# A change to a kernel

A Trainium2 kernel in raw Bass. Each change is traced through the code before it is run; then its result is given, and at the end why.

## The inputs

From the reference program:

~~~python
kernel_name = 'mk_rec_standalone_d1_rec_r8_21c91a'
~~~

The reference program's inputs, by name, type and shape:

~~~text
r_dense: float32 [512, 13]
r_sparse_idx: int32 [512, 26]
L0_rec_emb_tables: float32 [26, 12500, 64]
L0_rec_dw1: float32 [13, 64]
L0_rec_db1: float32 [64]
L0_rec_dw2: float32 [64, 64]
L0_rec_db2: float32 [64]
L0_rec_ow1: float32 [2079, 512]
L0_rec_ob1: float32 [512]
L0_rec_ow2: float32 [512, 256]
L0_rec_ob2: float32 [256]
L0_rec_ow3: float32 [256, 128]
L0_rec_ob3: float32 [128]
L0_rec_ow4: float32 [128, 1]
L0_rec_ob4: float32 [1]
~~~

## The kernel

This version passes the check below.

~~~python
from contextlib import ExitStack
import concourse.bass as bass
from concourse import mybir
B = 512
NF = 26
V = 12500
D = 64
ND = 13
NE = NF + 1
H1, H2, H3 = 512, 256, 128
P = 128
TILES = B // P
LAST = TILES - 1
FIELD_CHUNKS = NF // 2
QUAD = 32
GROUPS = [(0, 4), (4, 8), (8, 12), (12, 13)]
NG = len(GROUPS)
SLOTS = 7
QUAD_SLOTS = [6, 6, 7, 7]
PLACES = 4 * SLOTS
DENSE_PLACE = SLOTS - 1
IDLE_PLACE = 2 * SLOTS - 1
EVEN_PLACE = 2 * SLOTS
ODD_PLACES = [0, 1, 2, 3, 7, 8, 9, 10, 4, 5, 11, 12, 27]
ONES_ROW = PLACES
CHUNKS = FIELD_CHUNKS + SLOTS
W_GROUP = 4
W_GROUPS = CHUNKS // W_GROUP
BANK_FROM = [0, P // 2, P]
EARLY = LAST * P
PACE = 256
Z1_STEPS = [(0, 1), (1, 2), (2, 4)]
K1 = H1 // P
LAYER2_STEPS = [[(0, 0)], [(0, 1), (1, 0), (1, 1)], [(0, 2), (0, 3), (1, 2), (1, 3)]]
DENSE_X, DENSE_W1, DENSE_W2, DENSE_B1, DENSE_B2 = 0, B, B + D, B + 2 * D, B + 2 * D + 1
DENSE_COLS = B + 2 * D + 2
IDENT, OW2, OW3 = 0, P, P + 4 * H2
OW4 = OW3 + 2 * H3
OB2, OB3, OB4 = OW4 + 1, OW4 + 3, OW4 + 4
SMALL_COLS = OW4 + 5
F32 = mybir.dt.float32
I32 = mybir.dt.int32
ACT = mybir.ActivationFunctionType
ALU = mybir.AluOpType
def place(field):
    return EVEN_PLACE + field // 2 if field % 2 == 0 else ODD_PLACES[field // 2]
def build(nc, idx, tables, dense_pack, small_pack, w1, out):
    with ExitStack() as ctx:
        def sb(name, shape, dt=F32):
            return ctx.enter_context(nc.sbuf_tensor(name, shape, dt))
        def ps(name, shape):
            return ctx.enter_context(nc.psum_tensor(name, shape, F32))
        def sem(name):
            return ctx.enter_context(nc.semaphore(name))
        idx_raw = sb("idx_raw", [P, TILES, NF], I32)
        idx_wrap = sb("idx_wrap", [P, TILES, NF], I32)
        idx_pos = sb("idx_pos", [P, TILES, NF], I32)
        table_base = sb("table_base", [P, TILES, NF], I32)
        rows = sb("rows", [P, TILES, NF], I32)
        gathered = sb("gathered", [P, TILES, NF, D])
        pace = sb("pace", [P, TILES * NF, PACE], mybir.dt.uint8)
        dense_sb = sb("dense_sb", [D, DENSE_COLS])
        small = sb("small", [P, SMALL_COLS])
        dense_h = sb("dense_h", [D, B])
        dense_emb = sb("dense_emb", [D, B])
        w = sb("w", [P, CHUNKS, H1])
        emb = sb("emb", [P, B, PLACES])
        pairs = sb("pairs", [P, TILES, SLOTS, P])
        z1 = sb("z1", [P, TILES, H1])
        z1t = sb("z1t", [P, K1, B])
        z2t = sb("z2t", [P, H2 // P, B])
        z3t = sb("z3t", [P, B])
        y = sb("y", [1, B])
        ident = small[:, IDENT:IDENT + P]
        ow2 = small[:, OW2:OW2 + 4 * H2].rearrange("p (k n) -> p k n", k=4)
        ow3 = small[:, OW3:OW3 + 2 * H3].rearrange("p (k n) -> p k n", k=2)
        ow4 = small[:, OW4:OW4 + 1]
        turned = [ps(f"turned{i}", [P, 512]) for i in range(2)]
        inter = [ps(f"inter{i}", [P, 512]) for i in range(2)]
        acc = [ps(f"acc{t}", [P, H1]) for t in range(TILES)]
        dense_mm1, dense_mm2 = inter[0][0:D, :], inter[1][0:D, :]
        idx_in = sem("idx_in")
        later_idx_in = sem("later_idx_in")
        base_made = sem("base_made")
        idx_step = sem("idx_step")
        rows_ready = sem("rows_ready")
        rows_done = sem("rows_done")
        dense_in = sem("dense_in")
        small_in = sem("small_in")
        w_in = [sem(f"w_in{i}") for i in range(W_GROUPS)]
        dense_mm = sem("dense_mm")
        dense_act = sem("dense_act")
        ones_set = sem("ones_set")
        group_in = [[sem(f"group_in{t}_{g}") for g in range(NG)] for t in range(TILES)]
        group_turned = sem("group_turned")
        kept_act = sem("kept_act")
        kept_dve = sem("kept_dve")
        dense_placed = sem("dense_placed")
        inter_done = sem("inter_done")
        moved_act = sem("moved_act")
        moved_dve = sem("moved_dve")
        acc_done = sem("acc_done")
        z1_done = sem("z1_done")
        z1_turn = sem("z1_turn")
        z1t_done = sem("z1t_done")
        z2_mm = sem("z2_mm")
        z2_act = sem("z2_act")
        z2_dve = sem("z2_dve")
        z3_mm = sem("z3_mm")
        z3_act = sem("z3_act")
        y_mm = sem("y_mm")
        y_done = sem("y_done")
        y_out = sem("y_out")
        block = ctx.enter_context(nc.Block())
        def tile_of(t):
            return slice(t * P, (t + 1) * P)
        def evens(t, g):
            c0, c1 = GROUPS[g]
            return emb[:, tile_of(t), EVEN_PLACE + c0:EVEN_PLACE + c1].rearrange("p b c -> p c b")
        def odds(t, g):
            c0, c1 = GROUPS[g]
            if g == 2:
                return emb[0:D, tile_of(t), 0:2 * SLOTS].rearrange("p b (h s) -> p h s b", s=SLOTS)[:, :, 4:6, :]
            first = ODD_PLACES[c0]
            return emb[0:D, tile_of(t), first:first + c1 - c0].rearrange("p b c -> p c b")
        def turned_odds(g):
            c0, c1 = GROUPS[g]
            bank = turned[g % 2][D:P, 0:(c1 - c0) * P]
            if g == 2:
                return bank.rearrange("p (h s b) -> p h s b", h=2, s=2)
            return bank.rearrange("p (c b) -> p c b", b=P)
        def turned_all(g):
            c0, c1 = GROUPS[g]
            return turned[g % 2][:, 0:(c1 - c0) * P].rearrange("p (c b) -> p c b", b=P)
        def move(copy, t, k, quads):
            b0, b1 = BANK_FROM[k:k + 2]
            bank = inter[k]
            for j in quads:
                for q in range(4):
                    top = QUAD_SLOTS[q]
                    src = bank[QUAD * j:QUAD * j + PLACES, 0:(b1 - b0) // 4 * PLACES] \
                        .rearrange("p (n g) -> p n g", g=PLACES)[:, :, SLOTS * q:SLOTS * q + top]
                    dst = pairs[QUAD * q:QUAD * q + PLACES, t, 0:top, b0:b1] \
                        .rearrange("p s (n j) -> p n s j", j=4)[:, :, :, j]
                    last = copy(dst, src)
            return last
        def z1_bank(t, step):
            return (inter[0], inter[1], turned[0])[step] if t == LAST else acc[t]
        @block.sync
        def _(sp):
            sp.dma_start(idx_raw[:, 0:1, :], idx[:, 0:1, :]).then_inc(idx_in, 16)
            sp.dma_start(idx_raw[:, 1:TILES, :], idx[:, 1:TILES, :]).then_inc(later_idx_in, 16)
            for g in range(W_GROUPS):
                groups = slice(g * W_GROUP, (g + 1) * W_GROUP)
                sp.dma_start(w[:, groups, :], w1[:, groups, :]).then_inc(w_in[g], 16)
            sp.wait_ge(y_done, 2)
            sp.dma_start(out, y[:]).then_inc(y_out, 16)
            sp.wait_ge(y_out, 16)
        @block.gpsimd
        def _(pool):
            nc.gpsimd.iota(table_base[:], pattern=[[0, TILES], [V, NF]], base=0,
                           channel_multiplier=0).then_inc(base_made, 1)
            pool.wait_ge(rows_ready, 1)
            for t in range(TILES):
                if t == 1:
                    pool.wait_ge(rows_done, 1)
                for g, (c0, c1) in enumerate(GROUPS):
                    for s in range(2 * c0, 2 * c1):
                        pool.indirect_dma_start(
                            out=gathered[:, t, s, :], out_offset=None, in_=tables,
                            in_offset=bass.IndirectOffsetOnAxis(ap=rows[:, t, s:s + 1], axis=0),
                        ).then_inc(group_in[t][g], 16)
                        nc.gpsimd.memset(pace[:, t * NF + s, :], 0)
        @block.tensor
        def _(pe):
            pe.wait_ge(dense_in, 16)
            nc.tensor.matmul(dense_mm1, dense_sb[0:ND, DENSE_W1:DENSE_W1 + D],
                             dense_sb[0:ND, DENSE_X:DENSE_X + B], start=True, stop=True).then_inc(dense_mm, 1)
            pe.wait_ge(dense_act, 1)
            nc.tensor.matmul(dense_mm2, dense_sb[:, DENSE_W2:DENSE_W2 + D],
                             dense_h[:], start=True, stop=True).then_inc(dense_mm, 1)
            pe.wait_ge(small_in, 16)
            def turn(t, g):
                c0, c1 = GROUPS[g]
                pe.wait_ge(group_in[t][g], 2 * (c1 - c0) * 16)
                if g >= 2:
                    kept(t, g - 2)
                elif t:
                    kept(t - 1, g + 2)
                for c in range(c0, c1):
                    mm = nc.tensor.transpose(turned[g % 2][:, (c - c0) * P:(c - c0 + 1) * P],
                                             gathered[:, t, 2 * c:2 * c + 2, :].rearrange("p f d -> p (f d)"), ident)
                mm.then_inc(group_turned, 1)
            def kept(t, g):
                pe.wait_ge(kept_dve if g % 2 else kept_act, t * 2 + g // 2 + 1)
            def field_products(t, g):
                if t == 0:
                    pe.wait_ge(w_in[g], 16)
                kept(t, g)
                for c in range(*GROUPS[g]):
                    nc.tensor.matmul(acc[t][:], emb[:, tile_of(t), place(2 * c)], w[:, c, :],
                                     start=(c == 0), stop=False)
            def interactions(t, banks=(0, 1)):
                if t == 0:
                    pe.wait_ge(dense_placed, 1)
                kept(t, 2)
                kept(t, 3)
                if t:
                    moved(t - 1)
                for k in banks:
                    for b in range(BANK_FROM[k], BANK_FROM[k + 1]):
                        j, n = b % 4, (b - BANK_FROM[k]) // 4
                        mm = nc.tensor.matmul(inter[k][QUAD * j:QUAD * j + PLACES, n * PLACES:(n + 1) * PLACES],
                                              emb[0:D, t * P + b, :], emb[0:D, t * P + b, :], start=True, stop=True)
                    mm.then_inc(inter_done, 1)
            def moved(t):
                pe.wait_ge(moved_act, t + 1)
                pe.wait_ge(moved_dve, t + 1)
            def pair_product(t):
                if t == 0:
                    pe.wait_ge(w_in[W_GROUPS - 2], 16)
                    pe.wait_ge(w_in[W_GROUPS - 1], 16)
                moved(t)
                for s in range(SLOTS):
                    mm = nc.tensor.matmul(acc[t][:], pairs[:, t, s, :], w[:, FIELD_CHUNKS + s, :],
                                          start=False, stop=(s == SLOTS - 1))
                mm.then_inc(acc_done, 1)
            def z1_to_features(t, steps):
                for step, (k0, k1) in enumerate(steps):
                    pe.wait_ge(z1_done, t + step + 1)
                    bank = z1_bank(t, step)
                    for k in range(k0, k1):
                        mm = nc.tensor.transpose(bank[:, k * P:(k + 1) * P],
                                                 z1[:, t, k * P:(k + 1) * P], ident)
                    mm.then_inc(z1_turn, 1)
            def layer2(samples, done, steps, banks):
                n = samples.stop - samples.start
                for step, products in enumerate(steps):
                    pe.wait_ge(z1t_done, done + step + 1)
                    for m, k in products:
                        mm = nc.tensor.matmul(banks[m][:, 0:n], ow2[:, k, m * P:(m + 1) * P],
                                              z1t[:, k, samples], start=(k == 0), stop=(k == K1 - 1))
                        if k == K1 - 1:
                            mm.then_inc(z2_mm, 1)
            def layer3(samples, part, bank):
                n = samples.stop - samples.start
                pe.wait_ge(z2_act, part + 1)
                nc.tensor.matmul(bank[:, 0:n], ow3[:, 0, :], z2t[:, 0, samples], start=True, stop=False)
                pe.wait_ge(z2_dve, part + 1)
                nc.tensor.matmul(bank[:, 0:n], ow3[:, 1, :], z2t[:, 1, samples], start=False, stop=True) \
                  .then_inc(z3_mm, 1)
            def layer4(samples, part, bank):
                n = samples.stop - samples.start
                pe.wait_ge(z3_act, part + 1)
                nc.tensor.matmul(bank[0:1, 0:n], ow4, z3t[:, samples], start=True, stop=True).then_inc(y_mm, 1)
            early, late = slice(0, EARLY), slice(EARLY, B)
            at_once = [(0, K1)]
            for t in range(TILES):
                if t:
                    interactions(t - 1)
                turn(t, 0)
                field_products(t, 0)
                if t:
                    pair_product(t - 1)
                    z1_to_features(t - 1, at_once)
                turn(t, 1)
                if t == LAST:
                    layer2(early, LAST - 1, [[(m, k) for m in range(2) for k in range(K1)]], (acc[0], acc[1]))
                field_products(t, 1)
                if t == LAST:
                    layer3(early, 0, acc[2])
                turn(t, 2)
                if t == LAST:
                    layer4(early, 0, acc[0])
                if t < LAST:
                    field_products(t, 2)
                turn(t, 3)
                if t < LAST:
                    field_products(t, 3)
            interactions(LAST, (0,))
            field_products(LAST, 2)
            interactions(LAST, (1,))
            field_products(LAST, 3)
            pair_product(LAST)
            z1_to_features(LAST, Z1_STEPS)
            layer2(late, LAST, LAYER2_STEPS, (acc[1], acc[2]))
            layer3(late, 1, turned[1])
            layer4(late, 1, inter[0])
        @block.scalar
        def _(act):
            act.dma_start(dense_sb[:], dense_pack).then_inc(dense_in, 16)
            act.dma_start(small[:], small_pack).then_inc(small_in, 16)
            act.wait_ge(dense_in, 16)
            act.wait_ge(dense_mm, 1)
            nc.scalar.activation(dense_h[:], dense_mm1, ACT.Relu,
                                 bias=dense_sb[:, DENSE_B1:DENSE_B1 + 1]).then_inc(dense_act, 1)
            act.wait_ge(dense_mm, 2)
            nc.scalar.activation(dense_emb[:], dense_mm2, ACT.Relu,
                                 bias=dense_sb[:, DENSE_B2:DENSE_B2 + 1]).then_inc(dense_act, 1)
            act.wait_ge(small_in, 16)
            def keep(t, g):
                act.wait_ge(group_turned, t * NG + g + 1)
                nc.scalar.activation(evens(t, g), turned_all(g), ACT.Copy)
                nc.scalar.activation(odds(t, g), turned_odds(g), ACT.Copy).then_inc(kept_act, 1)
            def moves(t):
                for k in range(2):
                    act.wait_ge(inter_done, t * 2 + k + 1)
                    last = move(lambda dst, src: nc.scalar.activation(dst, src, ACT.Copy), t, k, (0, 1))
                last.then_inc(moved_act, 1)
            def z1_relu(t, steps):
                act.wait_ge(acc_done, t + 1)
                for k0, k1 in steps:
                    nc.scalar.activation(z1[:, t, k0 * P:k1 * P], acc[t][:, k0 * P:k1 * P], ACT.Relu).then_inc(z1_done, 1)
            def z2_relu(samples, part, bank):
                act.wait_ge(z2_mm, part * 2 + 1)
                nc.scalar.activation(z2t[:, 0, samples], bank[:, 0:samples.stop - samples.start], ACT.Relu,
                                     bias=small[:, OB2:OB2 + 1]).then_inc(z2_act, 1)
            def z3_relu(samples, part, bank):
                act.wait_ge(z3_mm, part + 1)
                nc.scalar.activation(z3t[:, samples], bank[:, 0:samples.stop - samples.start], ACT.Relu,
                                     bias=small[:, OB3:OB3 + 1]).then_inc(z3_act, 1)
            act.wait_ge(ones_set, 2)
            act.wait_ge(dense_act, 2)
            nc.scalar.activation(emb[0:D, :, DENSE_PLACE], dense_emb[:], ACT.Copy)
            nc.scalar.activation(pairs[0:D, :, SLOTS - 1, :], dense_emb[:].rearrange("p (t b) -> p t b", b=P),
                                 ACT.Copy).then_inc(dense_placed, 1)
            early, late = slice(0, EARLY), slice(EARLY, B)
            at_once = [(0, K1)]
            for t in range(TILES):
                keep(t, 0)
                if t:
                    moves(t - 1)
                    z1_relu(t - 1, at_once)
                if t == LAST:
                    z2_relu(early, 0, acc[0])
                    z3_relu(early, 0, acc[2])
                keep(t, 2)
            moves(LAST)
            z1_relu(LAST, Z1_STEPS)
            z2_relu(late, 1, acc[1])
            z3_relu(late, 1, turned[1])
        @block.vector
        def _(dve):
            dve.wait_ge(idx_in, 16)
            def row_numbers(n, tiles, done):
                nc.vector.tensor_scalar(idx_wrap[:, tiles, :], idx_raw[:, tiles, :], 0, V, ALU.is_lt, ALU.mult) \
                  .then_inc(idx_step, 1)
                dve.wait_ge(idx_step, n + 1)
                nc.vector.scalar_tensor_tensor(idx_pos[:, tiles, :], idx_raw[:, tiles, :], -V,
                                               idx_wrap[:, tiles, :], ALU.max, ALU.add).then_inc(idx_step, 1)
                dve.wait_ge(idx_step, n + 2)
                dve.wait_ge(base_made, 1)
                nc.vector.scalar_tensor_tensor(rows[:, tiles, :], idx_pos[:, tiles, :], V - 1,
                                               table_base[:, tiles, :], ALU.min, ALU.add).then_inc(done, 1)
            row_numbers(0, slice(0, 1), rows_ready)
            dve.wait_ge(later_idx_in, 16)
            row_numbers(2, slice(1, TILES), rows_done)
            nc.vector.memset(pairs[:], 1.0).then_inc(ones_set, 1)
            nc.vector.memset(emb[:, :, IDLE_PLACE], 0.0).then_inc(ones_set, 1)
            dve.wait_ge(small_in, 16)
            def keep(t, g):
                dve.wait_ge(group_turned, t * NG + g + 1)
                nc.vector.tensor_copy(evens(t, g), turned_all(g))
                nc.vector.tensor_copy(odds(t, g), turned_odds(g)).then_inc(kept_dve, 1)
            def moves(t):
                for k in range(2):
                    dve.wait_ge(inter_done, t * 2 + k + 1)
                    last = move(nc.vector.tensor_copy, t, k, (2, 3))
                last.then_inc(moved_dve, 1)
            def z1_features(t, steps):
                for step, (k0, k1) in enumerate(steps):
                    dve.wait_ge(z1_turn, t + step + 1)
                    nc.vector.tensor_copy(z1t[:, k0:k1, tile_of(t)],
                                          z1_bank(t, step)[:, k0 * P:k1 * P].rearrange("p (k b) -> p k b", b=P)) \
                      .then_inc(z1t_done, 1)
            def z2_relu(samples, part, bank):
                dve.wait_ge(z2_mm, part * 2 + 2)
                nc.vector.tensor_scalar(z2t[:, 1, samples], bank[:, 0:samples.stop - samples.start],
                                        small[:, OB2 + 1:OB2 + 2], 0.0, ALU.add, ALU.max).then_inc(z2_dve, 1)
            def outputs(samples, part, bank):
                dve.wait_ge(y_mm, part + 1)
                nc.vector.tensor_scalar(y[:, samples], bank[0:1, 0:samples.stop - samples.start],
                                        small[0:1, OB4:OB4 + 1], None, ALU.add).then_inc(y_done, 1)
            early, late = slice(0, EARLY), slice(EARLY, B)
            at_once = [(0, K1)]
            for t in range(TILES):
                if t:
                    moves(t - 1)
                    z1_features(t - 1, at_once)
                keep(t, 1)
                if t == LAST:
                    z2_relu(early, 0, acc[1])
                    outputs(early, 0, acc[0])
                keep(t, 3)
            moves(LAST)
            z1_features(LAST, Z1_STEPS)
            z2_relu(late, 1, acc[2])
            outputs(late, 1, inter[0])
def lay_out(inputs):
    import numpy as np
    def given(name):
        return np.asarray(inputs[name])
    ow1 = given("L0_rec_ow1")
    w1 = np.zeros((P, CHUNKS, H1), ow1.dtype)
    fields = ow1[D:NE * D].reshape(FIELD_CHUNKS, P, H1)
    w1[:, 0:FIELD_CHUNKS] = fields.transpose(1, 0, 2)
    places = [DENSE_PLACE, *(place(s) for s in range(NF))]
    for g in range(1, NE):
        q, slot = divmod(places[g], SLOTS)
        for f in range(g):
            pair = NE * D + f * NE - f * (f + 1) // 2 + g - f - 1
            w1[QUAD * q + places[f], FIELD_CHUNKS + slot] = ow1[pair]
    w1[0:D, CHUNKS - 1] = ow1[0:D]
    w1[ONES_ROW, FIELD_CHUNKS] = given("L0_rec_ob1")
    dense_pack = np.zeros((D, DENSE_COLS), ow1.dtype)
    dense_pack[0:ND, DENSE_X:DENSE_X + B] = given("r_dense").T
    dense_pack[0:ND, DENSE_W1:DENSE_W1 + D] = given("L0_rec_dw1")
    dense_pack[:, DENSE_W2:DENSE_W2 + D] = given("L0_rec_dw2")
    dense_pack[:, DENSE_B1] = given("L0_rec_db1")
    dense_pack[:, DENSE_B2] = given("L0_rec_db2")
    small = np.zeros((P, SMALL_COLS), ow1.dtype)
    small[:, IDENT:IDENT + P] = np.eye(P, dtype=ow1.dtype)
    small[:, OW2:OW2 + 4 * H2] = given("L0_rec_ow2").reshape(4, P, H2).transpose(1, 0, 2).reshape(P, -1)
    small[:, OW3:OW3 + 2 * H3] = given("L0_rec_ow3").reshape(2, P, H3).transpose(1, 0, 2).reshape(P, -1)
    small[:, OW4:OW4 + 1] = given("L0_rec_ow4")
    small[:, OB2:OB2 + 2] = given("L0_rec_ob2").reshape(2, P).T
    small[:, OB3] = given("L0_rec_ob3")
    small[0, OB4] = given("L0_rec_ob4")[0]
    idx = given("r_sparse_idx").reshape(TILES, P, NF).transpose(1, 0, 2)
    return {
        "idx": np.ascontiguousarray(idx),
        "tables": given("L0_rec_emb_tables").reshape(NF * V, D),
        "dense_pack": dense_pack,
        "small_pack": small,
        "w1": w1,
    }
def kernel(**inputs):
    import concourse.bacc as bacc
    from concourse.bass_utils import run_bass_kernel_spmd
    nc = bacc.Bacc("TRN2", target_bir_lowering=False, num_devices=1)
    arrays = lay_out(inputs)
    args = [nc.dram_tensor(name, a.shape, mybir.dt.from_np(a.dtype), kind="ExternalInput").ap()
            for name, a in arrays.items()]
    out = nc.dram_tensor("out", (1, B), F32, kind="ExternalOutput").ap()
    build(nc, *args, out)
    got = run_bass_kernel_spmd(nc, [arrays], core_ids=[0])
    return got.results[0]["out"].reshape(B, 1)
~~~

## The check

Each version is built for the chip and then run in the instruction-level simulator with its race detector on. The run must end, and the outputs must be finite and agree with the reference within bounds. A version can fail by a data race, a semaphore race, a deadlock, NaN or inf, wrong values, a read of memory that it has not written, or a refusal by the build. The simulator fills memory that was never written with NaN and refuses most reads of bytes that still belong to an earlier tile. The race detector takes semaphore waits and drains, with what follows from them, as order. Queue order serves between TensorE's matmuls and transposes, except in the row-tile case below; on another engine it does not order a compute instruction's write after an earlier compute instruction's read, whatever the distance. It also counts as data races, when nothing orders them, two engines on one PSUM bank and 32-partition quadrant, reads included; two matmuls from different row tiles of one tiling mode into one bank and quadrant; and two Pool instructions in which different Q7 cores both read or both write the same 16 partitions, the cores being counted from each operand's start partition. A wait on an engine's compute instruction covers its earlier compute instructions. Most reads of SBUF or PSUM bytes last written under another tensor's name are refused, padding included.

## Change 1, to the kernel above

~~~diff
--- before.py
+++ after.py
@@ -28,7 +28,8 @@
 W_GROUPS = CHUNKS // W_GROUP
 BANK_FROM = [0, P // 2, P]
 EARLY = LAST * P
-PACE = 256
+PACE = 192
+HOLDS = [7, 10]
 Z1_STEPS = [(0, 1), (1, 2), (2, 4)]
 K1 = H1 // P
 LAYER2_STEPS = [[(0, 0)], [(0, 1), (1, 0), (1, 1)], [(0, 2), (0, 3), (1, 2), (1, 3)]]
@@ -92,6 +93,7 @@
         dense_act = sem("dense_act")
         ones_set = sem("ones_set")
         group_in = [[sem(f"group_in{t}_{g}") for g in range(NG)] for t in range(TILES)]
+        gathers_held = sem("gathers_held")
         group_turned = sem("group_turned")
         kept_act = sem("kept_act")
         kept_dve = sem("kept_dve")
@@ -170,7 +172,10 @@
                             out=gathered[:, t, s, :], out_offset=None, in_=tables,
                             in_offset=bass.IndirectOffsetOnAxis(ap=rows[:, t, s:s + 1], axis=0),
                         ).then_inc(group_in[t][g], 16)
-                        nc.gpsimd.memset(pace[:, t * NF + s, :], 0)
+                        paced = nc.gpsimd.memset(pace[:, t * NF + s, :], 0)
+                        if t and s in HOLDS:
+                            paced.then_inc(gathers_held, 1)
+                            pool.wait_ge(inter_done, 2 * (t - 1) + HOLDS.index(s) + 1)
         @block.tensor
         def _(pe):
             pe.wait_ge(dense_in, 16)
@@ -193,26 +198,30 @@
                 mm.then_inc(group_turned, 1)
             def kept(t, g):
                 pe.wait_ge(kept_dve if g % 2 else kept_act, t * 2 + g // 2 + 1)
-            def field_products(t, g):
+                if t == LAST and g == NG - 1:
+                    pe.wait_ge(kept_act, t * 2 + 3)
+            def field_products(t, g, chunks=None):
                 if t == 0:
                     pe.wait_ge(w_in[g], 16)
                 kept(t, g)
-                for c in range(*GROUPS[g]):
+                for c in range(*(chunks or GROUPS[g])):
                     nc.tensor.matmul(acc[t][:], emb[:, tile_of(t), place(2 * c)], w[:, c, :],
                                      start=(c == 0), stop=False)
-            def interactions(t, banks=(0, 1)):
-                if t == 0:
-                    pe.wait_ge(dense_placed, 1)
-                kept(t, 2)
-                kept(t, 3)
-                if t:
-                    moved(t - 1)
-                for k in banks:
-                    for b in range(BANK_FROM[k], BANK_FROM[k + 1]):
-                        j, n = b % 4, (b - BANK_FROM[k]) // 4
-                        mm = nc.tensor.matmul(inter[k][QUAD * j:QUAD * j + PLACES, n * PLACES:(n + 1) * PLACES],
-                                              emb[0:D, t * P + b, :], emb[0:D, t * P + b, :], start=True, stop=True)
-                    mm.then_inc(inter_done, 1)
+            def interactions(t, k):
+                if k == 0:
+                    if t == 0:
+                        pe.wait_ge(dense_placed, 1)
+                    kept(t, 2)
+                    kept(t, 3)
+                    if t:
+                        moved(t - 1)
+                if t < LAST:
+                    pe.wait_ge(gathers_held, 2 * t + k + 1)
+                for b in range(BANK_FROM[k], BANK_FROM[k + 1]):
+                    j, n = b % 4, (b - BANK_FROM[k]) // 4
+                    mm = nc.tensor.matmul(inter[k][QUAD * j:QUAD * j + PLACES, n * PLACES:(n + 1) * PLACES],
+                                          emb[0:D, t * P + b, :], emb[0:D, t * P + b, :], start=True, stop=True)
+                mm.then_inc(inter_done, 1)
             def moved(t):
                 pe.wait_ge(moved_act, t + 1)
                 pe.wait_ge(moved_dve, t + 1)
@@ -257,29 +266,32 @@
             at_once = [(0, K1)]
             for t in range(TILES):
                 if t:
-                    interactions(t - 1)
+                    interactions(t - 1, 0)
                 turn(t, 0)
+                if t:
+                    interactions(t - 1, 1)
                 field_products(t, 0)
                 if t:
                     pair_product(t - 1)
                     z1_to_features(t - 1, at_once)
                 turn(t, 1)
-                if t == LAST:
-                    layer2(early, LAST - 1, [[(m, k) for m in range(2) for k in range(K1)]], (acc[0], acc[1]))
-                field_products(t, 1)
-                if t == LAST:
-                    layer3(early, 0, acc[2])
-                turn(t, 2)
-                if t == LAST:
-                    layer4(early, 0, acc[0])
                 if t < LAST:
+                    field_products(t, 1)
+                    turn(t, 2)
                     field_products(t, 2)
-                turn(t, 3)
-                if t < LAST:
+                    turn(t, 3)
                     field_products(t, 3)
-            interactions(LAST, (0,))
-            field_products(LAST, 2)
-            interactions(LAST, (1,))
+            layer2(early, LAST - 1, [[(m, k) for m in range(2) for k in range(K1)]], (acc[0], acc[1]))
+            field_products(LAST, 1)
+            layer3(early, 0, acc[2])
+            layer4(early, 0, acc[0])
+            turn(LAST, 2)
+            turn(LAST, 3)
+            c0, c1 = GROUPS[2]
+            interactions(LAST, 0)
+            field_products(LAST, 2, (c0, c0 + 2))
+            interactions(LAST, 1)
+            field_products(LAST, 2, (c0 + 2, c1))
             field_products(LAST, 3)
             pair_product(LAST)
             z1_to_features(LAST, Z1_STEPS)
@@ -302,11 +314,11 @@
                 act.wait_ge(group_turned, t * NG + g + 1)
                 nc.scalar.activation(evens(t, g), turned_all(g), ACT.Copy)
                 nc.scalar.activation(odds(t, g), turned_odds(g), ACT.Copy).then_inc(kept_act, 1)
-            def moves(t):
-                for k in range(2):
-                    act.wait_ge(inter_done, t * 2 + k + 1)
-                    last = move(lambda dst, src: nc.scalar.activation(dst, src, ACT.Copy), t, k, (0, 1))
-                last.then_inc(moved_act, 1)
+            def moves(t, k):
+                act.wait_ge(inter_done, t * 2 + k + 1)
+                last = move(lambda dst, src: nc.scalar.activation(dst, src, ACT.Copy), t, k, (0, 1))
+                if k == 1:
+                    last.then_inc(moved_act, 1)
             def z1_relu(t, steps):
                 act.wait_ge(acc_done, t + 1)
                 for k0, k1 in steps:
@@ -327,15 +339,20 @@
             early, late = slice(0, EARLY), slice(EARLY, B)
             at_once = [(0, K1)]
             for t in range(TILES):
+                if t:
+                    moves(t - 1, 0)
                 keep(t, 0)
                 if t:
-                    moves(t - 1)
+                    moves(t - 1, 1)
                     z1_relu(t - 1, at_once)
                 if t == LAST:
                     z2_relu(early, 0, acc[0])
                     z3_relu(early, 0, acc[2])
                 keep(t, 2)
-            moves(LAST)
+            act.wait_ge(group_turned, TILES * NG)
+            nc.scalar.activation(odds(LAST, NG - 1), turned_odds(NG - 1), ACT.Copy).then_inc(kept_act, 1)
+            moves(LAST, 0)
+            moves(LAST, 1)
             z1_relu(LAST, Z1_STEPS)
             z2_relu(late, 1, acc[1])
             z3_relu(late, 1, turned[1])
@@ -362,11 +379,11 @@
                 dve.wait_ge(group_turned, t * NG + g + 1)
                 nc.vector.tensor_copy(evens(t, g), turned_all(g))
                 nc.vector.tensor_copy(odds(t, g), turned_odds(g)).then_inc(kept_dve, 1)
-            def moves(t):
-                for k in range(2):
-                    dve.wait_ge(inter_done, t * 2 + k + 1)
-                    last = move(nc.vector.tensor_copy, t, k, (2, 3))
-                last.then_inc(moved_dve, 1)
+            def moves(t, k):
+                dve.wait_ge(inter_done, t * 2 + k + 1)
+                last = move(nc.vector.tensor_copy, t, k, (2, 3))
+                if k == 1:
+                    last.then_inc(moved_dve, 1)
             def z1_features(t, steps):
                 for step, (k0, k1) in enumerate(steps):
                     dve.wait_ge(z1_turn, t + step + 1)
@@ -385,14 +402,19 @@
             at_once = [(0, K1)]
             for t in range(TILES):
                 if t:
-                    moves(t - 1)
+                    moves(t - 1, 0)
+                    moves(t - 1, 1)
                     z1_features(t - 1, at_once)
                 keep(t, 1)
                 if t == LAST:
                     z2_relu(early, 0, acc[1])
                     outputs(early, 0, acc[0])
-                keep(t, 3)
-            moves(LAST)
+                if t < LAST:
+                    keep(t, 3)
+            dve.wait_ge(group_turned, TILES * NG)
+            nc.vector.tensor_copy(evens(LAST, NG - 1), turned_all(NG - 1)).then_inc(kept_dve, 1)
+            moves(LAST, 0)
+            moves(LAST, 1)
             z1_features(LAST, Z1_STEPS)
             z2_relu(late, 1, acc[2])
             outputs(late, 1, inter[0])
~~~

### Trace

1. Hunks in order.
- `PACE` 256→192 shrinks `pace`; `HOLDS = [7, 10]`.
- New semaphore `gathers_held`.
- Pool: for t ≥ 1 the memsets at s = 7 and 10 increment `gathers_held`, then Pool waits on `inter_done`.
- PE: `kept(3, 3)` gains `kept_act >= 9`; `field_products` takes a chunk range; `interactions` handles one bank `inter[k]` and waits on `gathers_held` for t < 3.
- PE order: `interactions(t-1, 0)`, `turn(t, 0)`, `interactions(t-1, 1)`. For tile 3, `layer4(early)` moves before `turn(3, 2)`, and group 2's products are split in two.
- ACT: `moves` works per bank, with bank 0 before `keep(t, 0)`; a new copy of `odds(3, 3)` from `turned[1]`.
- DVE: `moves` works per bank; `keep(3, 3)` shrinks to the `evens(3, 3)` copy.

2. Pool against PE: do the holds close a cycle? Groups cover s = 0..7, 8..15, 16..23, 24..25.
- t = 1, s = 7: the gather is issued, the memset takes `gathers_held` to 1, and Pool waits `inter_done >= 1`. PE's `interactions(0, 0)` waits `gathers_held >= 1`, `dense_placed`, `kept(0, 2)` and `kept(0, 3)`. `kept(0, 2)` and `kept(0, 3)` rest on tile 0, whose gathers carry no hold. `inter_done` becomes 1.
- `turn(1, 0)` needs `group_in[1][0] >= 128`. That is eight gathers, s = 0..7, all issued before the hold.
- s = 10: `gathers_held` reaches 2 and Pool waits `inter_done >= 2`. PE reaches `interactions(0, 1)` after `turn(1, 0)`, finds 2, and increments.
- t = 3: `gathers_held` reaches 5 and 6; Pool waits 2·2+0+1 = 5 and 6. `interactions(2, k)` waits 4+k+1 = 5, 6.
- `interactions(2, 0)` needs all of tile 2 kept, and Pool passed tile 2's last hold (`inter_done >= 4`) earlier.

Each semaphore has a single incrementing engine, six and eight increments in all. The cycle stays open.

3. ACT against PE in the new order, t = 1.
- `moves(0, 0)` waits `inter_done >= 1`.
- `keep(1, 0)` waits `group_turned >= 5`. `turn(1, 0)` waits `kept(0, 2)`, which is `kept_act >= 2`, done on trip 0.
- `moves(0, 1)` waits `inter_done >= 2`; `interactions(0, 1)` waits only on Pool.
- `field_products(1, 0)` needs `kept_act >= 3` from `keep(1, 0)`. `pair_product(0)` needs `moved_act`, `moved_dve >= 1`.

ACT's order follows PE's at every point.

4. Is `inter[1]` rewritten while still being read, now that k = 1 has no `moved` wait? `interactions(t, 0)` runs `moved(t - 1)` earlier on the PE queue. `moved_act` and `moved_dve` ride on the last copy of the k = 1 moves, and that covers each engine's earlier copies of both banks. For t = 0, `inter[1]` held `dense_mm2`. ACT reads it before the copy that increments `dense_placed`, which PE waits for at k = 0. ACT reads quadrants 0 and 1 (`quads (0, 1)`) and DVE quadrants 2 and 3, each after `inter_done` for that bank. PE meanwhile writes `turned[0]` or the other bank. Closed by `if t: moved(t - 1)`.

5. Writes into `pairs` tile t. ACT and DVE differ in `j`, so their bytes are disjoint. `pair_product(t)` waits `moved(t)`, which still comes once per tile: values 1..4.

6. The tail of tile 3 on PE.
- `layer2(early)` waits `z1t_done >= 3`, DVE's reads of `acc[0..2]`, then writes `acc[0]` and `acc[1]`.
- `field_products(3, 1)` waits `kept_dve >= 7`. DVE does `keep(3, 1)` after `z1_features(2)`, at `group_turned >= 14`.
- `layer3` waits `z2_act`, `z2_dve >= 1`. ACT and DVE reach those after `z1_relu(2)` and `keep(3, 1)`.
- `layer4(early, 0, acc[0])` waits `z3_act >= 1`, which covers ACT's earlier `z2_relu` read of `acc[0]`.
- `turn(3, 2)` waits `kept_act >= 7` (`keep(3, 0)`). ACT's `keep(3, 2)` waits 15, after `z3_relu`.
- `turn(3, 3)` rewrites `turned[1]` after `kept_dve >= 7`. DVE's `outputs(early)` needs only `y_mm >= 1`, which is already issued.

No wait here points at work queued behind it.

7. The split of `keep(3, 3)`: do two engines read one bank and quadrant together?
- `GROUPS[3] = (12, 13)` and g % 2 = 1, so both read `turned[1]`.
- ACT: `act.wait_ge(group_turned, TILES * NG)`, then a read of `turned_odds(3)` = `turned[1][D:P, 0:128]`. That is partitions 64..127, quadrants 2 and 3.
- DVE: `dve.wait_ge(group_turned, TILES * NG)`, then a read of `turned_all(3)` = `turned[1][:, 0:128]`. That is partitions 0..127, all four quadrants.

Both are released by the 16th `group_turned` increment and overlap on quadrants 2 and 3.

8. Does anything order the two reads? ACT's last waits before its copy are `group_turned` 15 and 16, `z2_mm` and `z3_mm`. DVE's last are `y_mm >= 1` and `group_turned >= 16`. The 16th increment follows PE's `kept_dve >= 7`, which covers DVE only through `keep(3, 1)`. The `evens` copy is increment 8. In the other direction, DVE learns of ACT through `z3_act >= 1` and `kept_act >= 7`, and the new copy is increment 9. The only waits on 8 and 9 are in `kept(3, 3)` on PE, after both reads. The Trainium skill, "PSUM — Partial Sum Buffer", states that two engines on one bank and quadrant collide, a ScalarE read against a VectorE read included. The check counts that as a data race. Before the change one engine made both copies of each group, so the two copies were not two engines on one bank and quadrant. No line orders this pair.

9. Remaining places.
- `kept_act` counts two per tile to 8, and the new copy makes 9 = 3·2+3. `kept_dve` reaches 8 = 3·2+1+1. `interactions(3, 0)` therefore reads place 27 (`ODD_PLACES[12]`) and place 26 only after both copies.
- The SBUF targets differ: place 14+12 = 26 against 27.
- The chunk ranges (8, 10), (10, 12) and 12 cover all chunks, each with `start=False` onto `acc[3]`, which was opened at c = 0.
- `layer3(late, 1, turned[1])` writes long after `kept(3, 3)`.
- `pace` slices stay disjoint, one row per memset.

10. Weighing. Steps 2 to 6 close the deadlock and bank-reuse questions, so the run should reach group 3 of tile 3. There the ACT and DVE reads of `turned[1]`, quadrants 2 and 3, have no order in the wait graph on any schedule. No earlier fault was found, and the values would otherwise be right. The forecast is a PSUM bank conflict reported as a data race.

Verdict before the run: it fails with a data race (chance of passing: 4 in 100).

### Result

The version failed with a data race.

~~~text
PsumBankConflict: PSUM bank conflict (core 0): Activation READ(turned1) and the earlier DVE READ(turned1) both use PSUM bank 1, partitions 64-95, and nothing orders them: the earlier instruction is DVE instruction #76 and engine Activation is only synchronized with DVE instructions through #74.
Prior Instruction I-1513 : DVE TensorCopy wait:S[group_turned]>=16 out=[dt.float32@emb_set+10778:[[14336, 128], [28, 128]]] in=[dt.float32@turned1_set:[[512, 128], [1, 128]]]  update:S[kept_dve]++1
Current Instruction I-1381 : ACT Activation wait:S[group_turned]>=16 out=[dt.float32@emb_set+10779:[[14336, 64], [28, 128]]] in=[dt.float32@turned1_set+32768:[[512, 64], [1, 128]], 0, 1, 0] func=ActivationFunctionType.Copy  update:S[kept_act]++1
~~~

## Trying a fix

Steps 7 and 8 found this: I-1513 (DVE `evens`) and I-1381 (ACT `odds`) both read `turned1`, partitions 64-95, after `group_turned` 16. Repair must separate engines by quadrant; dividing `evens` at `D` keeps the copies parallel, where a wait would serialize them.

~~~diff
--- before.py
+++ after.py
@@ -351,4 +351,5 @@
                 keep(t, 2)
             act.wait_ge(group_turned, TILES * NG)
+            nc.scalar.activation(evens(LAST, NG - 1)[D:P], turned_all(NG - 1)[D:P], ACT.Copy)
             nc.scalar.activation(odds(LAST, NG - 1), turned_odds(NG - 1), ACT.Copy).then_inc(kept_act, 1)
             moves(LAST, 0)
@@ -413,5 +414,5 @@
                     keep(t, 3)
             dve.wait_ge(group_turned, TILES * NG)
-            nc.vector.tensor_copy(evens(LAST, NG - 1), turned_all(NG - 1)).then_inc(kept_dve, 1)
+            nc.vector.tensor_copy(evens(LAST, NG - 1)[0:D], turned_all(NG - 1)[0:D]).then_inc(kept_dve, 1)
             moves(LAST, 0)
             moves(LAST, 1)
~~~

DVE now reads only quadrants 0 and 1 of `turned[1]`, ACT only 2 and 3. Place 26 is written in two disjoint halves. The counts stay 8 and 9, and the ninth `kept_act` covers ACT's added copy, so `kept(3, 3)` still guards every reader. The risks are the partition slice of a rearranged view and a later fault that the first hid. The remaining tail waits trace cleanly, so a pass is likely. Chance of passing: 92 in 100.

The patched version passed the check.

The pass confirms that no bank and quadrant of `turned[1]` is read by both engines unordered, and that the partition slices build. The patch cures the fault and adds no wait, though it was not run on a chip. ACT takes one more copy, of `evens` on partitions 64 to 127, so the split is less clean than the change had it. Separation by quadrant was not the only repair: a wait by ACT on `kept_dve >= 8` would order the reads instead, giving up their overlap.

## Why change 1 failed

The rule is in the check's text and in the Trainium skill, "PSUM — Partial Sum Buffer": two engines on one bank and quadrant collide, read against read included. The page reports status 1004 and mostly wrong data for colliding readers on trn2, so a chip would be harmed where the copies overlap in time (not run). Before the change DVE alone made both copies.

The trace in hindsight. The forecast was right. Step 7 found the pair, and step 8 rightly concluded that nothing orders it. Step 8 stops one instruction short: it takes the order from DVE only through `keep(3, 1)`, whose last copy is #73, but PE also waits `z2_dve >= 1` in `layer3` before `turn(3, 3)`. That wait carries the order through DVE's `z2_relu`, #74, the number in the message. It still ends before the `evens` copy, so the conclusion holds. Step 4 says that PE meanwhile writes `turned[0]` or the other bank; during the moves out of `inter[1]` it also writes an `acc` bank, in `field_products`. That is a different bank again, so step 4's conclusion holds too.

The patched version keeps the Pool holds, the per-bank `interactions` and the reordered tail, so its simulator pass agrees with steps 2 to 6 and 9 on deadlock and bank reuse. The trace named no second fault, and the run showed none.

To carry over. When the evacuation of one PSUM tile is divided between ScalarE and VectorE, list the bank and 32-partition quadrants each copy reads. A shared quadrant needs waits that order the two engines, directly or through a third, or a division of the copies along quadrants, or a separate bank, even when both only read.
